# A change to a kernel

A Trainium2 kernel in raw Bass. Each change is traced through the code before it is run; then its result is given, and at the end why.

## The inputs

The reference program's inputs, by name, type and shape:

~~~text
x: float32 [4, 512, 128]
ctx_1024: float32 [4, 77, 128]
mask_BxSxS2_ff1: float32 [4, 512, 77]
mask_BxS2_bf0: bool [4, 77]
mask_BxS2_bf1: bool [4, 77]
g_xattn: float32 [4]
g_ffn: float32 [4]
L0_xattn_Wq: float32 [128, 128]
L0_xattn_bq: float32 [128]
L0_xattn_Wk: float32 [128, 128]
L0_xattn_bk: float32 [128]
L0_xattn_Wv: float32 [128, 128]
L0_xattn_bv: float32 [128]
L0_ffn_W_fc: float32 [512, 128]
L0_ffn_ln_w: float32 [512]
L0_ffn_ln_b: float32 [512]
L0_ffn_W_proj: float32 [128, 512]
L1_xattn_Wq: float32 [128, 128]
L1_xattn_bq: float32 [128]
L1_xattn_Wk: float32 [128, 128]
L1_xattn_bk: float32 [128]
L1_xattn_Wv: float32 [128, 128]
L1_xattn_bv: float32 [128]
L1_xattn_Wo: float32 [128, 128]
L1_xattn_bo: float32 [128]
L1_xattn_logit_scale: float32 [16]
L1_xattn_bias_table: float32 [257, 16]
L1_ffn_gate_w: float32 [128, 64]
L1_ffn_gate_b: float32 [64]
L1_ffn_w1: float32 [64, 128, 512]
L1_ffn_b1: float32 [64, 512]
L1_ffn_w2: float32 [64, 512, 128]
L1_ffn_b2: float32 [64, 128]
L2_xattn_ln_x_g: float32 [128]
L2_xattn_ln_x_b: float32 [128]
L2_xattn_ln_l_g: float32 [128]
L2_xattn_ln_l_b: float32 [128]
L2_xattn_qn_g: float32 [64]
L2_xattn_kn_g: float32 [64]
L2_xattn_Wq: float32 [128, 1024]
L2_xattn_Wkv: float32 [128, 2048]
L2_xattn_Wout: float32 [1024, 128]
L2_xattn_bout: float32 [128]
L2_ffn_router_w: float32 [128, 8]
L2_ffn_w1: float32 [8, 128, 352]
L2_ffn_v1: float32 [8, 128, 352]
L2_ffn_w2: float32 [8, 352, 128]
L2_ffn_bias: float32 [128]
L3_xattn_Wq: float32 [128, 128]
L3_xattn_Wk: float32 [128, 128]
L3_xattn_Wv: float32 [128, 128]
L3_xattn_Wo: float32 [128, 128]
L3_xattn_q_norm_w: float32 [8]
L3_xattn_k_norm_w: float32 [8]
L3_ffn_Wg: float32 [16, 128]
L3_ffn_We_gate: float32 [16, 64, 128]
L3_ffn_We_up: float32 [16, 64, 128]
L3_ffn_We_down: float32 [16, 128, 64]
L3_ffn_Ws_gate: float32 [256, 128]
L3_ffn_Ws_up: float32 [256, 128]
L3_ffn_Ws_down: float32 [128, 256]
L3_ffn_Wsg: float32 [1, 128]
~~~

## The kernel

This version passes the check below. Parts that the changes do not touch are left out, as marked.

~~~python
from contextlib import ExitStack, contextmanager
import concourse.bass as bass
import numpy as np
from concourse import mybir
F32 = mybir.dt.float32
BF16 = mybir.dt.bfloat16
I32 = mybir.dt.int32
U32 = mybir.dt.uint32
ALU = mybir.AluOpType
ACT = mybir.ActivationFunctionType
AX = mybir.AxisListType
B, S, D = 4, 512, 128
T = B * S
P = 128
TILES = T // P
QT = S // P
SK = 77
H, DH = 16, 8
QUAD, HQ = 4, 4
ROWS = HQ * SK
CH = 3
CR = -(-ROWS // CH)
NEG = -131072.0
LN_EPS = 1e-5
LOG_EXP = "natural_log_exp_and_others"
GELU = "gelu_and_others"
def rows_of(i):
    return min(CR, ROWS - i * CR)
# ... lines 29 to 32 left out
    def sem(self, name):
        if self.phases:
            self.phases[-1].append(self.nc.alloc_semaphore(name))
            return self.phases[-1][-1]
        return self.ctx.enter_context(self.nc.semaphore(name))
# ... lines 38 to 55 left out
    c.rowmask = c.keep("rowmask", [P, CH, 32])
# ... lines 57 to 91 left out
def layer_norm(c, name, pieces, loads=None, scratch=None, eps=LN_EPS):
# ... lines 93 to 95 left out
    with ExitStack() as ctx, c.phase():
# ... lines 97 to 103 left out
        with nc.Block() as block:
# ... lines 105 to 109 left out
            def _(pe):
                def variance(i):
                    w = pieces[i][2]
                    pe.wait_ge(squared, i + 1)
                    nc.tensor.matmul(var[:, i % 4, :w], c.mean[:, :], sq[:, i % 2, :w],
                                     start=True, stop=True).then_inc(var_ready, 1)
# ... lines 116 to 175 left out
def ternary_ffn(c, name, gate, weights, more_loads):
# ... lines 177 to 181 left out
    with ExitStack() as ctx, c.phase():
# ... lines 183 to 186 left out
        def sem(n):
            return c.sem(f"{name}_{n}")
# ... lines 189 to 210 left out
        with nc.Block() as block:
# ... lines 212 to 215 left out
            def _(pe):
                def up(n):
# ... lines 218 to 327 left out
            def _(dve):
                def normal(b):
                    dve.wait_ge(rstd_ready, b + 1)
                    nc.vector.tensor_tensor(c.xn[:, tokens(b)], CY[:, b, :], rstd[:, b % 2, :],
                                            ALU.mult).then_inc(normed, 1)
                def variance(b):
                    dve.wait_ge(mu_sq, b + 1)
                    nc.vector.scalar_tensor_tensor(out=v[:, b, :], in0=MM[:, 1, :], scalar=1.0 / NJ, in1=mu2[:, :],
                                                   op0=ALU.mult, op1=ALU.subtract).then_inc(var_made, 1)
# ... lines 337 to 426 left out
    def __init__(self, c, ctx, name, E, weight, bias=None):
        self.c, self.name, self.E, self.weight, self.bias = c, name, E, weight, bias
# ... lines 429 to 523 left out
def sorted_glu_moe(c, name, gate, more_loads):
# ... lines 525 to 529 left out
    with ExitStack() as whole, c.phase():
        def sem(n):
            return c.sem(f"{name}_{n}")
# ... lines 533 to 537 left out
        with ExitStack() as ctx:
# ... lines 539 to 541 left out
            bias = sb("bias", [P, 2])
# ... lines 543 to 552 left out
            with ExitStack() as own:
# ... lines 554 to 593 left out
                with nc.Block() as block:
# ... lines 595 to 607 left out
                    def _(pe):
                        def variance(b):
                            pe.wait_ge(squared, b + 1)
                            if b >= 2:
                                pe.wait_ge(logged, b - 1)
                            nc.tensor.matmul(VAR[:, b % 2, :], c.mean[:, :], sq[:, b % 2, :], start=True,
                                             stop=True).then_inc(var_ready, 1)
# ... lines 615 to 628 left out
                        def centre(b):
                            nc.tensor.matmul(CEN[:, b, :], c.center[:, :], c.xT[:, tokens(b)], start=True,
                                             stop=True).then_inc(centred, 1)
# ... lines 632 to 665 left out
                    def _(act):
# ... lines 667 to 671 left out
                        def scale(b):
# ... lines 673 to 675 left out
                            nc.scalar.activation(lnv[:, b % 2, :], VAR[:, b % 2, :], ACT.Ln,
                                                 bias=LN_EPS).then_inc(logged, 1)
# ... lines 678 to 706 left out
                    def _(dve):
                        def normal(b):
                            dve.wait_ge(rstd_ready, b + 1)
                            nc.vector.tensor_tensor(c.xn[:, tokens(b)], CEN[:, b, :], rstd[:, b % 2, :],
                                                    ALU.mult).then_inc(normed, 1)
# ... lines 712 to 870 left out
            with nc.Block() as block:
# ... lines 872 to 893 left out
                def _(pe):
# ... lines 895 to 899 left out
                    def up(n, at):
# ... lines 901 to 1011 left out
                def _(act):
                    def keep_rows(n):
                        act.wait_ge(rows_turned, n + 1)
                        if n >= 2:
                            act.wait_ge(v_ready, n - 1)
                        nc.scalar.copy(xsT[:, n % 2, :], XT[:, 0:P]).then_inc(xs_ready, 1)
                    def wide_part(n):
# ... lines 1019 to 1021 left out
                        nc.scalar.copy(hvT[:, n % 2, 0:2 * P], HT[:, 0, 0:2 * P]).then_inc(wide_kept, 1)
# ... lines 1023 to 1047 left out
        self.gate, self.up, self.down = (sb(n, [P, 10, P]) for n in ("Wg", "Wu", "Wd"))
# ... lines 1049 to 1058 left out
def shared_moe(c, name, gate, weights, out):
# ... lines 1060 to 1063 left out
    with ExitStack() as ctx, c.phase():
# ... lines 1065 to 1068 left out
        def sem(n):
            return c.sem(f"{name}_{n}")
# ... lines 1071 to 1084 left out
        wrows = nc.dram_tensor("weight_rows", [B - 1, E, S], F32, kind="Internal").ap()
# ... lines 1086 to 1107 left out
        with nc.Block() as block:
            @block.sync
            def _(sp):
                for b in range(1, B):
# ... lines 1112 to 1114 left out
                    rows = wrows[b - 1, :, :].rearrange("(u h) t -> h u t", h=2)
# ... lines 1116 to 1125 left out
            def _(pe):
                def variance(b):
                    pe.wait_ge(squared, b + 1)
                    if b >= 2:
                        pe.wait_ge(logged, b - 1)
                    nc.tensor.matmul(BP[:, b % 2, :], c.mean[:, :], sq[:, b % 2, :], start=True,
                                     stop=True).then_inc(var_ready, 1)
# ... lines 1133 to 1211 left out
            def _(act):
                def scale(b):
# ... lines 1214 to 1216 left out
                    nc.scalar.activation(lnv[:, b % 2, :], BP[:, b % 2, :], ACT.Ln, bias=LN_EPS).then_inc(logged, 1)
# ... lines 1218 to 1225 left out
                def keep_turned(b):
                    act.wait_ge(turned, b + 1)
                    nc.scalar.copy(wf[:, b - 1, :], Y[0:E, 1, :]).then_inc(kept, 1)
# ... lines 1229 to 1255 left out
            def _(dve):
                steps = 0
                def normal(b):
                    dve.wait_ge(rstd_ready, b + 1)
                    nc.vector.tensor_tensor(c.xn[:, tokens(b)], GU[:, b, :], rstd[:, b % 2, :],
                                            ALU.mult).then_inc(normed, 1)
# ... lines 1262 to 1404 left out
def capacity_moe(c, name, gate, ring):
# ... lines 1406 to 1409 left out
    with ExitStack() as whole, c.phase():
        def sem(n):
            return c.sem(f"{name}_{n}")
# ... lines 1413 to 1415 left out
        with ExitStack() as ctx:
# ... lines 1417 to 1428 left out
            with ExitStack() as own:
# ... lines 1430 to 1463 left out
                with nc.Block() as block:
# ... lines 1465 to 1475 left out
                    def _(pe):
                        def variance(b):
                            pe.wait_ge(squared, b + 1)
                            if b >= 2:
                                pe.wait_ge(logged, b - 1)
                            nc.tensor.matmul(VAR[:, b % 2, :], c.mean[:, :], sq[:, b % 2, :], start=True,
                                             stop=True).then_inc(var_ready, 1)
# ... lines 1483 to 1519 left out
                        def centre(b):
                            nc.tensor.matmul(CEN[:, b, :], c.center[:, :], c.xT[:, tokens(b)], start=True,
                                             stop=True).then_inc(centred, 1)
# ... lines 1523 to 1549 left out
                    def _(act):
# ... lines 1551 to 1555 left out
                        def scale(b):
# ... lines 1557 to 1559 left out
                            nc.scalar.activation(lnv[:, b % 2, :], VAR[:, b % 2, :], ACT.Ln,
                                                 bias=LN_EPS).then_inc(logged, 1)
# ... lines 1562 to 1591 left out
                    def _(dve):
                        def normal(b):
                            dve.wait_ge(rstd_ready, b + 1)
                            nc.vector.tensor_tensor(c.xn[:, tokens(b)], CEN[:, b, :], rstd[:, b % 2, :],
                                                    ALU.mult).then_inc(normed, 1)
# ... lines 1597 to 1746 left out
            with nc.Block() as block:
# ... lines 1748 to 1777 left out
                def _(pe):
# ... lines 1779 to 1784 left out
                    def up(n):
# ... lines 1786 to 1883 left out
                def _(act):
                    def keep_rows(n):
# ... lines 1886 to 1888 left out
                        nc.scalar.copy(xsT[:, n % 2, :], XT[:, n % 2, 0:P]).then_inc(xs_ready, 1)
# ... lines 1890 to 1909 left out
def latent_attention(c, name, gate):
    nc, d = c.nc, c.dram
    NP, HD, NK = 8, 64, 5
    R = B * NP
    with ExitStack() as ctx, c.phase():
# ... lines 1915 to 1918 left out
        def sem(n):
            return c.sem(f"{name}_{n}")
        cn = sb("cn", [P, B * SK])
        Wq, Wk, Wv = (sb(n, [P, NP * P]) for n in ("Wq", "Wk", "Wv"))
        Wo = sb("Wo", [P, NP, P])
        vec = sb("vec", [P, 8])
        cv = sb("cv", [P, 2])
# ... lines 1926 to 1947 left out
        TP, SP = ps("TP", [P, 2, S]), ps("SP", [P, 2, S])
# ... lines 1949 to 2013 left out
        with nc.Block() as block:
# ... lines 2015 to 2025 left out
            def _(pe):
                def centre(i):
                    src, _, w, _, _, bank, _ = PIECES[i]
                    if i == 2:
                        pe.wait_ge(ms_clipped, 3)
                    if i >= 3:
                        pe.wait_ge(n_normed, i)
                    nc.tensor.matmul(bank[:, 0:w], c.center[:, :], src, start=True, stop=True).then_inc(n_centred, 1)
                def variance(i):
                    w, bank = PIECES[i][2], PIECES[i][6]
                    pe.wait_ge(n_squared, i + 1)
                    if i >= 3:
                        pe.wait_ge(n_logged, i)
                    nc.tensor.matmul(bank[:, 0:w], c.mean[:, :], n_sq(i)[:, 0:w], start=True,
                                     stop=True).then_inc(n_var, 1)
                def project(g):
# ... lines 2042 to 2049 left out
                    nc.tensor.matmul(bank[:, 1, :], Wk[:, p * P:(p + 1) * P], c.xn[:, b * S:(b + 1) * S],
                                     start=True, stop=True).then_inc(k_ready, 1)
# ... lines 2052 to 2088 left out
                def first_values(i):
# ... lines 2090 to 2103 left out
                    mm.then_inc(v_ready, 1)
# ... lines 2105 to 2109 left out
                def maxima(g, u):
                    b, p = divmod(g, NP)
                    if u == 0:
                        pe.wait_ge(q_cast, g + 1)
                        pe.wait_ge(k_cast, g + 1)
                    if g * NK + u:
                        pe.wait_ge(s_used, g * NK + u)
                    else:
                        pe.wait_ge(c_clipped, 1)
                    if g == 1 and u == 0:
                        pe.wait_ge(negm_ready, 1)
                    if u == QT and g < NP:
                        pe.wait_ge(c_cast, p // 2 + 1)
                    if u < QT:
                        for h in range(2):
                            mm = nc.tensor.matmul(SP[:, h, :], qnb[half(h), g % 4, u * P:(u + 1) * P],
                                                  knb[half(h), g % 4, :], start=True, stop=True)
                    else:
                        for h in range(2):
                            nc.tensor.matmul(SP[:, h, 0:QT * SK].rearrange("q (t k) -> q t k", t=QT),
                                             c.onesb[half(h), :],
                                             negQ[half(h), b:b + 1, :].broadcast_to([HD, QT, SK]),
                                             start=True, stop=False, skip_group_check=True)
                        for t in range(QT):
                            for h in range(2):
                                mm = nc.tensor.matmul(SP[:, h, t * SK:(t + 1) * SK],
                                                      qnb[half(h), g % 4, t * P:(t + 1) * P],
                                                      kncb[half(h), p, b * SK:(b + 1) * SK],
                                                      start=False, stop=True, skip_group_check=True)
                    mm.then_inc(s_ready, 1)
# ... lines 2140 to 2145 left out
                def scores(r, k):
                    n, keys = width(k), keys_of(r, k)
# ... lines 2148 to 2179 left out
                def make_values(r):
# ... lines 2181 to 2183 left out
                    nc.tensor.matmul(QP[:, :], c.xn[:, b * S + j * P:b * S + (j + 1) * P],
                                     Wv[:, (g % 2) * S:(g % 2 + 1) * S], start=True, stop=True).then_inc(v_ready, 1)
# ... lines 2186 to 2289 left out
            def _(act):
                def square_x(i):
                    _, _, w, _, _, bank, _ = PIECES[i]
                    act.wait_ge(n_centred, i + 1)
                    if i >= 2:
                        act.wait_ge(n_var, i - 1)
                    nc.scalar.activation(n_sq(i)[:, 0:w], bank[:, 0:w], ACT.Square).then_inc(n_squared, 1)
# ... lines 2297 to 2311 left out
                def square_k(g):
                    act.wait_ge(k_ready, g + 1)
# ... lines 2314 to 2343 left out
                def keep_early(i):
                    act.wait_ge(v_ready, i + 1)
                    nc.scalar.copy(V[:, 0, i, :], MS[:, i, :]).then_inc(early_kept, 1)
                def keep_values(i):
                    act.wait_ge(v_ready, i + 1)
                    nc.scalar.copy(V[:, 0, i, :], KP[:, :]).then_inc(first_k, 1)
                def keep_later(i):
                    b, j = divmod(i, 2)
                    act.wait_ge(later_ready, i)
                    nc.scalar.copy(Vc[0:SK, b, j * S:(j + 1) * S], KP[0:SK, :]).then_inc(later_kept, 1)
                def exponentials(r, k):
                    n, b = width(k), r // NP
                    for h in range(2):
# ... lines 2357 to 2369 left out
                        nc.scalar.activation(prob[0:n, 2 * k + h, :], TP[0:n, h, :], ACT.Exp,
                                             bias=rowneg[0:n, b:b + 1] if k == 0 else 0.0).then_inc(p_ready, 1)
                def copy_values(r):
                    g, j = group(r), r % 4
                    act.wait_ge(v_ready, FIRST_V + r + 1)
                    nc.scalar.copy(V[:, g % 2, j, :], QP[:, :]).then_inc(v_copied, 1)
# ... lines 2376 to 2430 left out
            def _(dve):
# ... lines 2432 to 2451 left out
                def normal(i):
                    _, dst, w, _, at, bank, _ = PIECES[i]
                    dve.wait_ge(n_rooted, i + 1)
                    nc.vector.scalar_tensor_tensor(out=dst, in0=bank[:, 0:w], scalar=vec[:, at:at + 1],
                                                   in1=n_rs(i)[:, 0:w], op0=ALU.mult,
                                                   op1=ALU.mult).then_inc(n_normed, 1)
                    dve.wait_ge(n_normed, i + 1)
                    nc.vector.tensor_scalar(dst, dst, vec[:, at + 1:at + 2], None, ALU.add).then_inc(n_shifted, 1)
                def keep_raw(g):
# ... lines 2461 to 2466 left out
                    if g == 1:
                        dve.wait_ge(k_ready, 2)
# ... lines 2469 to 2481 left out
                def copy_first_values(i):
                    dve.wait_ge(v_ready, i + 1)
# ... lines 2484 to 2488 left out
                def reduce(g, u):
                    dve.wait_ge(s_ready, g * NK + u + 1)
                    if u < QT:
                        nc.vector.tensor_reduce(lat[:, g % 2, 2 * u:2 * u + 2], SP[:, :, :], AX.X, ALU.max,
                                                negate=True).then_inc(s_used, 1)
                    else:
                        nc.vector.tensor_reduce(con[:, g % 2, :].rearrange("q (t h) -> q h t", h=2),
                                                SP[:, :, 0:QT * SK].rearrange("q h (t k) -> q h t k", t=QT), AX.X,
                                                ALU.max, negate=True).then_inc(s_used, 1)
                def combine(g):
                    dve.wait_ge(s_used, g * NK + NK)
# ... lines 2500 to 2525 left out
                nc.vector.tensor_scalar(cv[:, 0:1], vec[:, 4:5], HD ** -0.5, None, ALU.mult).then_inc(prep, 1)
                nc.vector.tensor_tensor(cv[:, 1:2], vec[:, 6:7], c.gates[:, gate:gate + 1], ALU.mult).then_inc(prep, 1)
# ... lines 2528 to 2594 left out
            def _(pool):
                def cast_q(g):
                    pool.wait_ge(q_normed, g + 1)
                    nc.gpsimd.tensor_copy(qnb[:, g % 4, :], qn[:, g % 4, :]).then_inc(q_cast, 1)
# ... lines 2599 to 2649 left out
                nc.gpsimd.tensor_scalar(c.xT[:, :], c.xT[:, :], cv[:, 1:2], None, ALU.add).then_inc(prep, 1)
# ... lines 2651 to 2656 left out
class QuadTables:
    def __init__(self, c, ctx, name, wq, wk, wv, wo=None, mask=False, relbias=False, rope=False):
# ... lines 2659 to 2662 left out
        self.Wq, self.Wk, self.Wv = sb("Wq", [P, P]), sb("Wk", [P, P]), sb("Wv", [P, P])
# ... lines 2664 to 2670 left out
            self.maskT = sb("maskT", [P, B * CH, S])
# ... lines 2672 to 2685 left out
        self.k_in, self.loaded, self.tall_in = (c.sem(f"{name}_{n}") for n in ("k_in", "loaded", "tall_in"))
        self.bq_loaded = [c.sem(f"{name}_bq_loaded{i}") for i in range(3)] if relbias else []
    def load(self, sp):
        for dst, src in self.first:
            sp.dma_start(dst, src).then_inc(self.k_in, 16)
# ... lines 2691 to 2695 left out
    def load_tall(self, sp, dst, src):
        even = CR - CR % 16
        sp.dma_start(dst[0:even, :, :], src[0:even, :, :]).then_inc(self.tall_in, 16)
        sp.dma_start(dst[even:CR, :, :], src[even:CR, :, :]).then_inc(self.tall_in, 16)
# ... lines 2700 to 2706 left out
def quad_attention(c, name, gate, tables, bv=False, wo=False, mask=False, relbias=False, rope=False,
                   more_loads=None):
    nc, d = c.nc, c.dram
    with ExitStack() as ctx, c.phase():
# ... lines 2711 to 2714 left out
        def sem(n):
            return c.sem(f"{name}_{n}")
        adds = mask or relbias
        Wq, Wk, Wv, vec = tables.Wq, tables.Wk, tables.Wv, tables.vec
        k_in, loaded, tall_in, bq_loaded = tables.k_in, tables.loaded, tables.tall_in, tables.bq_loaded
        nfirst, nload = 16 * len(tables.first), 16 * len(tables.loads)
        cv = sb("cv", [P, 6])
        kT = sb("kT", [P, B * SK])
        vexp = sb("vexp", [P, B, CH * P])
        kexp = sb("kexp", [P, B, ROWS])
        kexpb = sb("kexpb", [P, B, ROWS], BF16)
        qT = sb("qT", [P, T])
        qb = sb("qb", [P, T], BF16)
# ... lines 2728 to 2730 left out
        lnd, rden, osb, on, up = (sb(n, [P, S]) for n in ("lnd", "rden", "osb", "on", "up"))
        if wo:
            Wo = tables.Wo
        if adds:
            added = sb("added", [P, QUAD, 512])
        if mask:
            maskT, maskQ = tables.maskT, tables.maskQ
            maskQb = sb("maskQb", [P, B * QT, SK], BF16)
        if relbias:
            tables.place_bias(ctx)
            biasT, biasQ, keym, rowm = tables.biasT, tables.biasQ, tables.keym, tables.rowm
            biasQb = sb("biasQb", [P, 3, QUAD * ROWS], BF16)
            negQ = sb("negQ", [P, B, SK], BF16)
            keep = sb("keep", [P, B * SK])
            rowkeep = sb("rowkeep", [P, B, 2 * CH])
# ... lines 2746 to 2753 stand in the diff
        turned = A[:, 0, 0:S // 2].bitcast(BF16)
        sq, lnv, rstd = prob[:, 0:2, :], prob[:, 2:4, :], prob[:, 4:6, :]
        (centred, squared, var_ready, logged, rstd_ready, normed) = (
            sem(n) for n in ("centred", "squared", "var_ready", "logged", "rstd_ready", "normed"))
        (k_ready, k_sq, k_ms, k_log, k_made, q_ready, q_sq, q_ms, q_log, q_rms, q_parts, q_added, q_made, q_cast,
         v_ready, v_made, consts, exp_scale, kb_made, masked, k_step, k_spread, tall_made) = (sem(n) for n in (
            "k_ready", "k_sq", "k_ms", "k_log", "k_made", "q_ready", "q_sq", "q_ms", "q_log", "q_rms", "q_parts",
            "q_added", "q_made", "q_cast", "v_ready", "v_made", "consts", "exp_scale", "kb_made", "masked", "k_step",
            "k_spread", "tall_made"))
        (s_ready, s_used, nm_turned, negm_ready, t_ready, t_added, p_ready, pv_done, den_log, den_ready, o_copied,
         o_normed, y_ready, up_ready, x_updated) = (sem(n) for n in (
            "s_ready", "s_used", "nm_turned", "negm_ready", "t_ready", "t_added", "p_ready", "pv_done", "den_log",
            "den_ready", "o_copied", "o_normed", "y_ready", "up_ready", "x_updated"))
# ... lines 2767 to 2772 stand in the diff
        with nc.Block() as block:
            if more_loads:
                @block.sync
                def _(sp):
# ... lines 2777 to 2782 left out
            def _(pe):
                def maxima(b, u):
                    t, half = u // 2, u % 2
                    bank = OD if b == 0 and half else A
                    if u == 0:
                        pe.wait_ge(q_cast, b + 1)
                        pe.wait_ge(kb_made, 1)
                    if b == 0 and u == 0 and rope:
                        pe.wait_ge(q_parts, 8)
                    if b == 0 and u == 1:
                        pe.wait_ge(logged, B)
                        if rope:
                            pe.wait_ge(q_log, B)
# ... lines 2796 to 2802 stand in the diff
                        pe.wait_ge(negm_ready, b)
                    for j in range(2):
                        g = 2 * half + j
                        out = bank[:, j, 0:ROWS]
                        if mask:
# ... lines 2808 to 2822 left out
                    mm.then_inc(s_ready, 1)
                def turn(b):
                    pe.wait_ge(s_used, (b + 1) * NU)
# ... lines 2826 to 2828 left out
                def scores(n):
                    b, i = divmod(n, CH)
                    r = rows_of(i)
                    if n:
                        pe.wait_ge(t_added if adds else p_ready, 2 * n)
                    for g in range(QUAD):
                        nc.tensor.matmul(TP[0:r, g, :], kexp[quarter(g), b, i * CR:i * CR + r],
                                         qT[quarter(g), b * S:(b + 1) * S], start=True, stop=False)
                    if i == 0:
                        pe.wait_ge(negm_ready, b + 1)
                    for g in range(QUAD):
                        nc.tensor.matmul(TP[0:r, g, :], c.sel[quarter(g), i * CR:i * CR + r],
                                         negm[quarter(g), b % 2, :], start=False, stop=True).then_inc(t_ready, 1)
                def values(n):
                    b, i = divmod(n, CH)
                    r = rows_of(i)
# ... lines 2845 to 2851 stand in the diff
                                         prob[0:r, 4 * (n % 2) + g, :], start=i == 0, stop=i == CH - 1)
                def sums(n):
                    b, i = divmod(n, CH)
                    r = rows_of(i)
                    if i == 0 and b:
                        pe.wait_ge(up_ready if wo else den_log, b)
                    for g in range(QUAD):
                        mm = nc.tensor.matmul(DEN[quarter(g), :], c.rowmask[0:r, i, :],
                                              prob[0:r, 4 * (n % 2) + g, :], start=i == 0, stop=i == CH - 1)
# ... lines 2861 to 2865 left out
                ctxall = c.ctxrep[:, :, 0:SK]
                def centre(b):
                    nc.tensor.matmul(TP[:, b, :], c.center[:, :], c.xT[:, b * S:(b + 1) * S], start=True,
                                     stop=True).then_inc(centred, 1)
                def variance(b):
                    pe.wait_ge(squared, b + 1)
                    if b >= 2:
                        pe.wait_ge(logged, b - 1)
                    nc.tensor.matmul(OD[:, b % 2, :], c.mean[:, :], sq[:, b % 2, :], start=True,
                                     stop=True).then_inc(var_ready, 1)
                def queries(b):
                    tokens = c.xn[:, b * S:(b + 1) * S]
                    pe.wait_ge(normed, b + 1)
                    nc.tensor.matmul(TP[:, b, :], Wq[:, :], tokens, start=True, stop=True).then_inc(q_ready, 1)
                def turned_queries(b):
# ... lines 2881 to 2884 left out
                    nc.tensor.matmul(A[:, b % 2, :], Wqp[:, :], c.xn[:, b * S:(b + 1) * S], start=True,
# ... lines 2886 to 2893 left out
                                     stop=True).then_inc(q_ms, 1)
                def own_values(b):
                    if rope:
# ... lines 2897 to 2903 stand in the diff
                                              start=True, stop=True)
# ... lines 2905 to 2926 stand in the diff
                    turned_queries(0)
                    variance(3)
                    squares(0)
                    queries(1)
                    turned_queries(1)
                    queries(2)
                    turned_queries(2)
                    own_values(0)
                    queries(3)
                    squares(1)
                    turned_queries(3)
                    own_values(1)
                    squares(2)
# ... lines 2940 to 2964 stand in the diff
                    scores(n)
                    if units:
                        maxima(b + 1, units[0])
                    if n:
                        values(n - 1)
                    if wo and i == 1 and b:
                        output(b - 1)
                    if units:
                        maxima(b + 1, units[1])
# ... lines 2974 to 2984 left out
            def _(act):
                def exponential(n, j):
# ... lines 2987 to 2990 left out
                    else:
                        act.wait_ge(t_ready, QUAD * n + 2 * j + 2)
# ... lines 2993 to 2997 left out
                def denominators(b):
                    act.wait_ge(pv_done, CH * b + CH)
# ... lines 3000 to 3004 left out
                    if b < B - 1:
                        nc.scalar.copy(osb[:, :], O[:, :]).then_inc(o_copied, 1)
                def raise_by(b):
                    act.wait_ge(y_ready if wo else o_normed, b + 1)
                    if b:
                        act.wait_ge(x_updated, b)
                    nc.scalar.activation(up[:, :], DEN[:, :] if wo else on[:, :], ACT.Identity, bias=cv[:, 2:3],
                                         scale=c.gates[:, gate:gate + 1]).then_inc(up_ready, 1)
                def square_x(b):
                    act.wait_ge(centred, b + 1)
                    if b >= 2:
                        act.wait_ge(var_ready, b - 1)
                    nc.scalar.activation(sq[:, b % 2, :], TP[:, b, :], ACT.Square).then_inc(squared, 1)
                def scale_x(b):
                    act.wait_ge(var_ready, b + 1)
                    if b >= 2:
                        act.wait_ge(normed, b - 1)
                    nc.scalar.activation(lnv[:, b % 2, :], OD[:, b % 2, :], ACT.Ln, bias=LN_EPS).then_inc(logged, 1)
# ... lines 3023 to 3030 stand in the diff
                act.wait_ge(k_ready, 1)
                if rope:
                    def square(b):
# ... lines 3034 to 3036 left out
                        nc.scalar.activation(rsq[:, b % 2, :], TP[:, b, :], ACT.Square).then_inc(q_sq, 1)
                    def rms(b):
                        act.wait_ge(q_ms, b + 1)
                        nc.scalar.activation(rln[:, b % 2, :], OD[:, b % 2, :], ACT.Ln,
                                             bias=DH * 1e-6).then_inc(q_log, 1)
                        act.wait_ge(q_log, b + 1)
# ... lines 3043 to 3053 stand in the diff
                    nc.scalar.activation(rden[:, 0:KV], TP[:, 3, 0:KV], ACT.Ln, bias=1e-6,
                                         scale=1.0 / DH).then_inc(k_log, 1)
                    scale_x(0)
                    act.wait_ge(k_log, 1)
                    nc.scalar.activation(osb[:, 0:KV], rden[:, 0:KV], ACT.Exp, scale=-0.5).then_inc(k_log, 1)
                    square_x(2)
                    scale_x(1)
                    square_x(3)
# ... lines 3062 to 3070 left out
                    hold(2)
                    rms(3)
                    hold(3)
                else:
                    nc.scalar.activation(kT[:, :], A[:, 0, 0:KV], ACT.Identity, bias=vec[:, 1:2]).then_inc(k_made, 1)
                    def own_queries(b):
# ... lines 3077 to 3085 stand in the diff
                    square_x(3)
                    act.wait_ge(consts, 3)
                    own_queries(0)
                    scale_x(2)
# ... lines 3090 to 3095 stand in the diff
                for n in range(N):
                    b, i = divmod(n, CH)
                    exponential(n, 0)
                    if i == 1 and b:
# ... lines 3100 to 3102 left out
                        denominators(b - 1)
                denominators(B - 1)
                raise_by(B - 1)
            @block.vector
# ... lines 3107 to 3113 stand in the diff
                        nm[:, t, 64 * half:64 * half + 64].rearrange("p (a x) -> p a x", a=2)[:, :, 0:HQ],
                        (OD if b == 0 and half else A)[:, :, 0:ROWS].rearrange("p a (h k) -> p a h k", h=HQ),
                        AX.X, ALU.max, negate=True).then_inc(s_used, 1)
                def shift(b):
                    dve.wait_ge(nm_turned, b + 1)
                    nc.vector.tensor_copy(negm[:, b % 2, :], turned).then_inc(negm_ready, 1)
                def add(n, j):
                    if not adds:
                        return
                    b, i = divmod(n, CH)
                    r, g = rows_of(i), 2 * j
                    dve.wait_ge(t_ready, QUAD * n + g + 2)
# ... lines 3126 to 3137 left out
                def normal(b):
                    dve.wait_ge(rstd_ready, b + 1)
                    nc.vector.tensor_tensor(c.xn[:, b * S:(b + 1) * S], TP[:, b, :], rstd[:, b % 2, :],
                                            ALU.mult).then_inc(normed, 1)
                dve.wait_ge(k_in, nfirst)
                nc.vector.memset(nm[:, :, :], 0.0).then_inc(consts, 1)
                if relbias:
                    dve.wait_ge(exp_scale, 1)
                    nc.vector.tensor_scalar(cv[:, 0:1], cv[:, 3:4], 4.0, DH ** -0.5, ALU.min,
                                            ALU.mult).then_inc(consts, 1)
                else:
                    nc.vector.memset(cv[:, 0:1], DH ** -0.5).then_inc(consts, 1)
                dve.wait_ge(consts, 2)
                nc.vector.tensor_tensor(cv[:, 1:2], vec[:, 0:1], cv[:, 0:1], ALU.mult).then_inc(consts, 1)
                if relbias:
                    rows = rowm[0:CR, :].rearrange("p (b i) -> p b i", b=B)
                    nc.vector.tensor_scalar(negQ[:, :, :], keym[:, :].rearrange("p (b k) -> p b k", b=B), NEG / 32,
                                            None, ALU.mult).then_inc(masked, 1)
                    nc.vector.tensor_scalar(rowkeep[0:CR, :, 0:CH], rows, -1.0, 1.0, ALU.mult,
                                            ALU.add).then_inc(masked, 1)
                    nc.vector.tensor_scalar(rowkeep[0:CR, :, CH:], rows, NEG, None, ALU.mult).then_inc(masked, 1)
# ... lines 3159 to 3163 left out
                elif rope:
                    dve.wait_ge(k_ready, 2)
# ... lines 3166 to 3173 left out
                    normal(0)
                    dve.wait_ge(k_step, 1)
                    dve.wait_ge(k_log, 2)
                    nc.vector.tensor_tensor(kT[:, :], prob[:, 6, 0:KV], osb[:, 0:KV], ALU.mult).then_inc(k_step, 1)
                else:
                    dve.wait_ge(k_made, 1)
                def spread_keys():
                    if rope:
                        dve.wait_ge(k_step, 2)
                    nc.vector.tensor_tensor(
                        kexp[:, :, :].rearrange("p b (h k) -> p b h k", h=HQ),
# ... lines 3185 to 3190 stand in the diff
                    i = b % 2
                    own = qT[:, b * S:(b + 1) * S]
                    dve.wait_ge(q_ready, (2, 4, 6, 8)[b])
                    dve.wait_ge(q_sq, b + 1)
                    nc.vector.scalar_tensor_tensor(out=own, in0=TP[:, b, :], scalar=vec[:, 6:7],
# ... lines 3196 to 3198 left out
                    nc.vector.scalar_tensor_tensor(out=rb[:, i, :], in0=A[:, i, :], scalar=vec[:, 7:8],
                                                   in1=qcs[:, 1, :], op0=ALU.mult, op1=ALU.mult).then_inc(q_parts, 1)
                def first_queries():
                    dve.wait_ge(q_parts, 2)
                    nc.vector.tensor_tensor(qT[:, 0:S], qT[:, 0:S], rb[:, 0, :], ALU.add).then_inc(q_added, 1)
                    dve.wait_ge(q_added, 1)
                    dve.wait_ge(q_rms, 1)
                    nc.vector.tensor_tensor(qT[:, 0:S], qT[:, 0:S], rr[:, 0, :], ALU.mult).then_inc(q_made, 1)
                    dve.wait_ge(q_made, 1)
                    nc.vector.tensor_copy(qb[:, 0:S], qT[:, 0:S]).then_inc(q_cast, 1)
                if not rope:
                    spread_keys()
                def spread_values(b):
                    dve.wait_ge(v_ready, b + 1)
                    for i, j in ((0, 2), (2, 3)):
                        r, n = rows_of(i), j - i
                        nc.vector.tensor_tensor(
                            vexp[0:r, b, i * P:j * P].rearrange("p (i g e) -> p i g e", i=n, g=QUAD),
# ... lines 3217 to 3224 stand in the diff
                    nc.vector.tensor_scalar(maskQb[:, :, :], maskQ[:, :, :], 1e4, -1e4, ALU.mult,
                                            ALU.add).then_inc(masked, 1)
                normal(2)
# ... lines 3228 to 3233 stand in the diff
                    parts(1)
                    parts(2)
# ... lines 3236 to 3243 stand in the diff
                                            ALU.add).then_inc(tall_made, 1)
                for b in range(B):
                    if wo and bv and b == B - 1:
# ... lines 3247 to 3257 stand in the diff
                                        c.gates[:, gate:gate + 1], ALU.mult).then_inc(consts, 1)
                shift(0)
                if relbias:
                    dve.wait_ge(tall_in, 32)
                for n in range(N):
                    b, i = divmod(n, CH)
                    units = UNITS[i] if b + 1 < B else ()
                    if mask and i == 0:
                        dve.wait_ge(tall_made, b + 1)
# ... lines 3267 to 3272 left out
                    if units and i == CH - 1:
# ... lines 3274 to 3278 left out
                nc.vector.tensor_tensor(c.xT[:, T - S:], c.xT[:, T - S:], up[:, :], ALU.add).then_inc(x_updated, 1)
                dve.wait_ge(x_updated, B)
            @block.gpsimd
            def _(pool):
                if relbias:
# ... lines 3284 to 3296 stand in the diff
                        nc.gpsimd.tensor_tensor(own, own, rb[:, b % 2, :], ALU.add).then_inc(q_added, 1)
                        pool.wait_ge(q_added, b + 1)
                        pool.wait_ge(q_rms, b + 1)
# ... lines 3300 to 3314 stand in the diff
                    nc.gpsimd.tensor_tensor(on[:, :], osb[:, :], rden[:, :], ALU.mult).then_inc(o_normed, 1)
                    pool.wait_ge(up_ready, b + 1)
                    tokens = c.xT[:, b * S:(b + 1) * S]
                    nc.gpsimd.tensor_tensor(tokens, tokens, up[:, :], ALU.add).then_inc(x_updated, 1)
def flamingo_kernel(nc, dram, out):
    with ExitStack() as ctx:
        c = Core(nc, ctx, dram)
        place_shared(c)
        with ExitStack() as until_moe:
            ring = ExpertRing(c, until_moe)
            ternary = TernaryWeights(c, until_moe)
            with ExitStack() as until_first:
                masked = QuadTables(c, until_first, "a0", "L0_Wq", "L0_Wk", "L0_Wv", mask=True)
# ... lines 3328 to 3341 left out
def shape_constants():
# ... lines 3343 to 3356 left out
    def rope(n, theta):
# ... lines 3358 to 3372 left out
def layout(i):
# ... lines 3374 to 3415 left out
    bias = a["L1_xattn_bias_table"][rel].transpose(2, 1, 0)
# ... lines 3417 to 3468 left out
~~~

## The check

Each version is built for the chip and then run in the instruction-level simulator with its race detector on. The run must end, and the outputs must be finite and agree with the reference within bounds. A version can fail by a data race, a semaphore race, a deadlock, NaN or inf, wrong values, a read of memory that it has not written, or a refusal by the build. The simulator fills memory that was never written with NaN and refuses most reads of bytes that still belong to an earlier tile.

## Change 1, to the kernel above

~~~diff
--- before.py
+++ after.py
@@ -2746,8 +2746,8 @@
         if rope:
             Wqp, Wkp, blk8, qcs, kcs = tables.Wqp, tables.Wkp, tables.blk8, tables.qcs, tables.kcs
             rsq, rln, rr, rb = (sb(n, [P, 2, S]) for n in ("rsq", "rln", "rr", "rb"))
-            v_kept, v_spread = sem("v_kept"), sem("v_spread")
-            held = (osb, up)
+        v_kept, v_spread = sem("v_kept"), sem("v_spread")
+        held = (osb, up)
         bq_cast = sem("bq_cast")
         TP, A, OD = ps("TP", [P, QUAD, 512]), ps("A", [P, 2, 512]), ps("OD", [P, 2, 512])
         O, DEN = OD[:, 0, :], OD[:, 1, :]
@@ -2767,6 +2767,7 @@
         NU = 2 * QT
         N = B * CH
         UNITS = ((0, 1, 2), (3, 4, 5), (6, 7))
+        FIRST = tuple(range(NU)) if rope else (0, 2, 1, 3, 4, 5, 6, 7)
         KV = B * SK
         def quarter(g):
             return slice(32 * g, 32 * g + 32)
@@ -2796,7 +2797,7 @@
                     if b == 0 and half == 0 and relbias and t < 3:
                         pe.wait_ge(bq_cast, t + 1)
                     if b == 0 and u >= 2:
-                        pe.wait_ge(s_used, u - 1)
+                        pe.wait_ge(s_used, FIRST.index(u - 2) + 1)
                     if b:
                         pe.wait_ge(s_used, b * NU + u)
                     if u == 0 and b:
@@ -2845,7 +2846,7 @@
                     if i == 0 and b:
                         pe.wait_ge(o_copied, b)
                     pe.wait_ge(p_ready, 2 * (n + 1))
-                    if rope and n == 0:
+                    if n == 0:
                         pe.wait_ge(v_spread, 4)
                     for g in range(QUAD):
                         nc.tensor.matmul(O[quarter(g), :], vexp[0:r, b, i * P + 32 * g:i * P + 32 * g + 32],
@@ -2897,7 +2898,7 @@
                         pe.wait_ge(q_parts, 2 * b + 1)
                         pe.wait_ge(q_sq, b + 1)
                     else:
-                        pe.wait_ge(q_cast, b + 1)
+                        pe.wait_ge(q_made, b + 1)
                     for i in range(CH):
                         mm = nc.tensor.matmul(TP[0:rows_of(i), b, i * P:(i + 1) * P],
                                               c.ctxrep[:, b, i * CR:i * CR + rows_of(i)], Wv[:, :],
@@ -2905,22 +2906,20 @@
                     if wo and bv and b == B - 1:
                         mm = nc.tensor.matmul(TP[:, b, 511:512], Wo[:, :], vec[:, 2:3], start=True, stop=True)
                     mm.then_inc(v_ready, 1)
-                for b in range(B - 1):
-                    centre(b)
-                pe.wait_ge(k_in, nfirst)
-                nc.tensor.matmul(A[:, 0, 0:KV], Wk[:, :], ctxall, start=True, stop=True).then_inc(k_ready, 1)
+                def keys():
+                    pe.wait_ge(k_in, nfirst)
+                    nc.tensor.matmul(A[:, 0, 0:KV], Wk[:, :], ctxall, start=True, stop=True).then_inc(k_ready, 1)
                 if rope:
+                    for b in range(B - 1):
+                        centre(b)
+                    keys()
                     nc.tensor.matmul(A[:, 1, 0:KV], Wkp[:, :], ctxall, start=True, stop=True).then_inc(k_ready, 1)
                     pe.wait_ge(k_sq, 1)
                     nc.tensor.matmul(TP[:, 3, 0:KV], blk8[:, :], lnd[:, 0:KV], start=True, stop=True).then_inc(k_ms, 1)
                     variance(0)
                     pe.wait_ge(k_log, 1)
                     centre(3)
-                else:
-                    centre(3)
-                    variance(0)
-                variance(1)
-                if rope:
+                    variance(1)
                     variance(2)
                     pe.wait_ge(loaded, nload)
                     queries(0)
@@ -2940,25 +2939,40 @@
                     own_values(2)
                     squares(3)
                     own_values(3)
+                    for u in FIRST:
+                        maxima(0, u)
                 else:
+                    centre(0)
+                    centre(1)
+                    keys()
+                    variance(0)
+                    centre(2)
+                    variance(1)
+                    centre(3)
                     pe.wait_ge(loaded, nload)
                     queries(0)
                     variance(2)
                     queries(1)
                     variance(3)
+                    pe.wait_ge(masked, 1)
+                    maxima(0, FIRST[0])
                     queries(2)
+                    maxima(0, FIRST[1])
+                    queries(3)
                     own_values(0)
-                    queries(3)
-                if adds:
-                    pe.wait_ge(masked, 1)
-                for u in range(NU):
-                    maxima(0, u)
-                    if not rope and u in (2, 4, 6):
-                        own_values(u // 2)
+                    maxima(0, FIRST[2])
+                    own_values(1)
+                    maxima(0, FIRST[3])
+                    own_values(2)
+                    maxima(0, FIRST[4])
+                    own_values(3)
+                    for u in FIRST[5:]:
+                        maxima(0, u)
                 turn(0)
-                pe.wait_ge(v_made, 4 if rope else 2 * B)
-                if rope:
-                    pe.wait_ge(v_kept, 4)
+                pe.wait_ge(v_made, 4)
+                pe.wait_ge(v_kept, 4)
+                if wo and bv:
+                    pe.wait_ge(consts, 4)
                 for n in range(N):
                     b, i = divmod(n, CH)
                     units = UNITS[i] if b + 1 < B else ()
@@ -3023,8 +3037,15 @@
                     act.wait_ge(logged, b + 1)
                     nc.scalar.activation(rstd[:, b % 2, :], lnv[:, b % 2, :], ACT.Exp, scale=-0.5)\
                         .then_inc(rstd_ready, 1)
+                def hold(b):
+                    act.wait_ge(v_ready, b + 1)
+                    for i, j in ((0, 2), (2, 3)):
+                        nc.scalar.copy(held[b - 2][0:rows_of(i), i * P:j * P],
+                                       TP[0:rows_of(i), b, i * P:j * P]).then_inc(v_kept, 1)
                 nc.scalar.preload_act_table_set(LOG_EXP)
                 square_x(0)
+                if not rope:
+                    square_x(1)
                 act.wait_ge(k_in, nfirst)
                 if relbias:
                     nc.scalar.activation(cv[:, 3:4], vec[:, 4:5], ACT.Exp).then_inc(exp_scale, 1)
@@ -3043,11 +3064,6 @@
                         if b >= 2:
                             act.wait_ge(q_made, b - 1)
                         nc.scalar.activation(rr[:, b % 2, :], rln[:, b % 2, :], ACT.Exp, scale=-0.5).then_inc(q_rms, 1)
-                    def hold(b):
-                        act.wait_ge(v_ready, b + 1)
-                        for i, j in ((0, 2), (2, 3)):
-                            nc.scalar.copy(held[b - 2][0:rows_of(i), i * P:j * P],
-                                           TP[0:rows_of(i), b, i * P:j * P]).then_inc(v_kept, 1)
                     nc.scalar.activation(lnd[:, 0:KV], A[:, 0, 0:KV], ACT.Square).then_inc(k_sq, 1)
                     square_x(1)
                     act.wait_ge(k_ms, 1)
@@ -3077,9 +3093,6 @@
                         act.wait_ge(q_ready, b + 1)
                         nc.scalar.activation(qT[:, b * S:(b + 1) * S], TP[:, b, :], ACT.Identity, bias=cv[:, 1:2],
                                              scale=cv[:, 0:1]).then_inc(q_made, 1)
-                        nc.scalar.activation(qb[:, b * S:(b + 1) * S], TP[:, b, :], ACT.Identity, bias=cv[:, 1:2],
-                                             scale=cv[:, 0:1]).then_inc(q_cast, 1)
-                    square_x(1)
                     scale_x(0)
                     square_x(2)
                     scale_x(1)
@@ -3090,6 +3103,8 @@
                     scale_x(3)
                     for b in range(1, B):
                         own_queries(b)
+                    hold(2)
+                    hold(3)
                 act.wait_ge(consts, 5 if wo and bv else 4)
                 if relbias:
                     act.wait_ge(masked, 3)
@@ -3107,7 +3122,7 @@
             def _(dve):
                 def reduce(b, u):
                     t, half = u // 2, u % 2
-                    dve.wait_ge(s_ready, b * NU + u + 1)
+                    dve.wait_ge(s_ready, b * NU + u + 1 if b else FIRST.index(u) + 1)
                     if b and u == 0:
                         dve.wait_ge(nm_turned, b)
                     nc.vector.tensor_reduce(
@@ -3185,6 +3200,8 @@
                         kT[:, :].rearrange("p (b a k) -> p b a k", b=B, a=1).broadcast_to([P, B, HQ, SK]),
                         c.quadmask[:, :].rearrange("p (b h k) -> p b h k", b=1, k=1).broadcast_to([P, B, HQ, SK]),
                         ALU.mult).then_inc(k_spread, 1)
+                    if not rope:
+                        normal(0)
                     dve.wait_ge(k_spread, 1)
                     nc.vector.tensor_copy(kexpb[:, :, :], kexp[:, :, :]).then_inc(kb_made, 1)
                 def parts(b):
@@ -3217,8 +3234,6 @@
                             TP[0:r, b, i * P:j * P].rearrange("p (i g e) -> p i g e", i=n, g=QUAD),
                             c.rowmask[0:r, i:j, :].rearrange("p i (g e) -> p i g e", g=1)
                             .broadcast_to([r, n, QUAD, 32]), ALU.mult).then_inc(v_made, 1)
-                if not rope:
-                    normal(0)
                 normal(1)
                 if mask:
                     dve.wait_ge(loaded, nload)
@@ -3228,6 +3243,8 @@
                 if rope:
                     dve.wait_ge(loaded, nload)
                     parts(0)
+                else:
+                    reduce(0, FIRST[0])
                 normal(3)
                 if rope:
                     first_queries()
@@ -3236,8 +3253,8 @@
                     spread_keys()
                     parts(3)
                     spread_values(0)
-                reduce(0, 0)
-                reduce(0, 1)
+                    reduce(0, FIRST[0])
+                reduce(0, FIRST[1])
                 if mask:
                     dve.wait_ge(tall_in, 32)
                     nc.vector.tensor_scalar(maskT[0:CR, 0:CH, :], maskT[0:CR, 0:CH, :], 1e4, -1e4, ALU.mult,
@@ -3247,11 +3264,11 @@
                         dve.wait_ge(v_ready, B)
                         nc.vector.tensor_tensor(cv[:, 4:5], TP[:, b, 511:512], vec[:, 3:4],
                                                 ALU.add).then_inc(consts, 1)
-                    if b == 1 or not rope:
+                    if b == 1 or b == 0 and not rope:
                         spread_values(b)
                     if b < 3:
-                        reduce(0, 2 * b + 2)
-                        reduce(0, 2 * b + 3)
+                        reduce(0, FIRST[2 * b + 2])
+                        reduce(0, FIRST[2 * b + 3])
                 if wo and bv:
                     dve.wait_ge(consts, 4)
                 nc.vector.tensor_tensor(cv[:, 2:3], cv[:, 4:5] if wo and bv else vec[:, 3:4] if wo else vec[:, 2:3],
@@ -3284,13 +3301,11 @@
                     for i in range(3):
                         pool.wait_ge(bq_loaded[i], 16)
                         nc.gpsimd.tensor_copy(biasQb[:, i:i + 1, :], biasQ[:, i:i + 1, :]).then_inc(bq_cast, 1)
-                if mask:
-                    pool.wait_ge(tall_in, 32)
-                    for b in range(1, B):
-                        pool.wait_ge(tall_made, b)
-                        rows = maskT[0:CR, b * CH:(b + 1) * CH, :]
-                        nc.gpsimd.tensor_scalar(rows, rows, 1e4, -1e4, ALU.mult, ALU.add).then_inc(tall_made, 1)
-                if rope:
+                if not rope:
+                    for b in range(B):
+                        pool.wait_ge(q_made, b + 1)
+                        nc.gpsimd.tensor_copy(qb[:, b * S:(b + 1) * S], qT[:, b * S:(b + 1) * S]).then_inc(q_cast, 1)
+                else:
                     for b in range(1, B):
                         own = qT[:, b * S:(b + 1) * S]
                         pool.wait_ge(q_parts, 2 * b + 2)
@@ -3300,15 +3315,21 @@
                         nc.gpsimd.tensor_tensor(own, own, rr[:, b % 2, :], ALU.mult).then_inc(q_made, 1)
                         pool.wait_ge(q_made, b + 1)
                         nc.gpsimd.tensor_copy(qb[:, b * S:(b + 1) * S], own).then_inc(q_cast, 1)
-                    for b in (2, 3):
-                        pool.wait_ge(v_kept, 2 * b - 2)
-                        for i, j in ((0, 2), (2, 3)):
-                            r, n = rows_of(i), j - i
-                            nc.gpsimd.tensor_tensor(
-                                vexp[0:r, b, i * P:j * P].rearrange("p (i g e) -> p i g e", i=n, g=QUAD),
-                                held[b - 2][0:r, i * P:j * P].rearrange("p (i g e) -> p i g e", i=n, g=QUAD),
-                                c.rowmask[0:r, i:j, :].rearrange("p i (g e) -> p i g e", g=1)
-                                .broadcast_to([r, n, QUAD, 32]), ALU.mult).then_inc(v_spread, 1)
+                for b in (2, 3):
+                    pool.wait_ge(v_kept, 2 * b - 2)
+                    for i, j in ((0, 2), (2, 3)):
+                        r, n = rows_of(i), j - i
+                        nc.gpsimd.tensor_tensor(
+                            vexp[0:r, b, i * P:j * P].rearrange("p (i g e) -> p i g e", i=n, g=QUAD),
+                            held[b - 2][0:r, i * P:j * P].rearrange("p (i g e) -> p i g e", i=n, g=QUAD),
+                            c.rowmask[0:r, i:j, :].rearrange("p i (g e) -> p i g e", g=1)
+                            .broadcast_to([r, n, QUAD, 32]), ALU.mult).then_inc(v_spread, 1)
+                if mask:
+                    pool.wait_ge(tall_in, 32)
+                    for b in range(1, B):
+                        pool.wait_ge(tall_made, b)
+                        rows = maskT[0:CR, b * CH:(b + 1) * CH, :]
+                        nc.gpsimd.tensor_scalar(rows, rows, 1e4, -1e4, ALU.mult, ALU.add).then_inc(tall_made, 1)
                 for b in range(B - 1):
                     pool.wait_ge(den_ready, b + 1)
                     pool.wait_ge(o_copied, b + 1)
~~~

### Trace

1. Hunks in order.
- a: `v_kept`, `v_spread`, `held = (osb, up)` exist for all variants.
- b: `FIRST`, non-rope (0,2,1,3,4,5,6,7).
- c: `maxima` batch-0 `s_used` wait goes through `FIRST.index`.
- d: `values(0)` waits `v_spread>=4` always.
- e: non-rope `own_values` waits `q_made`, not `q_cast`.
- f: PE prologue reordered; maxima interleaved; final waits `v_made 4`, `v_kept 4`, `consts 4`.
- g: `hold` shared; `square_x(1)` earlier on ACT.
- h: ACT `qb` write removed; `hold(2)`, `hold(3)` added.
- i: `reduce` wait through `FIRST`; `normal(0)` moves into `spread_keys`; reduces reordered; DVE spreads only b=0,1.
- j: Pool casts `qT` to `qb`, spreads `held` for b=2,3; mask block moves last.

2. Rope path. `FIRST` is the identity: `FIRST.index(u-2)+1 = u-1`, `FIRST.index(u)+1 = u+1`. PE order is centre 0-2, keys, Wkp, variance(0), centre(3), variance(1), variance(2), as before. The removed `if adds: pe.wait_ge(masked, 1)` now stands only in the non-rope branch; which flags each call passes is left out. DVE order is unchanged.

3. Non-rope units. PE issues u = 0,2,1,3,4,5,6,7, so `s_ready` counts 1..8 in that order; DVE reduces `FIRST[0]`, `FIRST[1]`, then FIRST[2..7], waiting 1..8. Counts agree. Banks: even u in A, odd u in OD. Waits: u=2 needs `s_used>=1` (reduce 0, A); u=3 needs index(1)+1=3; u=4 needs index(2)+1=2; u=5 needs 4; u=6 needs 5; u=7 needs index(5)+1=6. Each is the previous reader of the same banks. u=1 waits `logged>=B`, the last Ln out of OD. Each count comes from one DVE stream, so one increment meets it.

4. First write of A by maxima(0,0). The prior reader is ACT `nc.scalar.activation(kT[:, :], A[:, 0, 0:KV], ...)` incrementing `k_made`. maxima waits `kb_made`, which DVE raises after a `k_made` wait. The lines 3159-3163 for relbias are left out; `kb_made` still follows `kexp`, built from `kT`. Ordered.

5. Is `masked` ready at the earlier wait? In the mask variant DVE runs normal(1), `maskQb` (`masked`=1), normal(2). normal(1) needs variance(1), issued before the PE wait. In relbias `negQ` is raised at the top. The new `pe.wait_ge(masked, 1)` in a call with neither flag and no rope would never be met; the ACT branch and flags printed give mask, relbias and rope variants, and the other call lines are left out.

6. Deadlock trace, non-rope. ACT: sq0, sq1, kT, scale0, sq2, scale1, sq3, oq0, scale2, scale3, oq1-3, hold2, hold3. PE: c0, c1, keys, var0, c2, var1, c3, q0, var2, q1, var3, m0, q2, m2, q3, ov0, m1, ov1, m3, ov2, m4, ov3, m5-7. DVE: kexp, n0, kexpb, n1, mask, n2, r0, n3, r2, sv0, r1, r3, sv1, r4, r5, r6, r7.
- scale2 needs var2 and `normed>=1`: var2 needs sq2 (var0) and `logged>=1`. Met.
- var3 needs sq3 (c3, var1) and `logged>=2`. Met.
- m0 needs `q_cast>=1`: Pool after oq0 (`q_made` 1), after q0. In relbias Pool first does three bias casts that wait only on DMAs.
- n2 needs scale2, before r0. r0 needs m0. n3 needs scale3: var3 and `normed>=2`.
- q2 needs n2; m2 needs r0; q3 needs n3; ov0 needs `q_made>=1`; m1 needs `logged>=4`.
- r2 needs m2; sv0 needs ov0; r1 needs m1; m3 needs r1; ov1 needs oq1; r3; sv1; ov2 needs oq2; m4 needs r2; ov3 needs oq3; m5 needs r3; m6 needs r4; m7 needs r5.
With `wo and bv`, DVE at b=3 waits `v_ready>=4`, after r7; ov3 precedes. No cycle forms.

7. TP[:, b] handoffs. centre writes, ACT squares, DVE normal reads, queries waits `normed`; normal follows rstd, which follows the square through variance. own_queries is now the single reader, so `q_made>=b+1` covers ov(b). The Pool cast reads `qT` in SBUF after `q_made`, fp32 to bf16 as in rope; legal. Then b=0,1 are read by DVE (`v_made` 2 each, total 4) and b=2,3 by ACT (`v_kept` 4). `scores(0)` overwrites all four banks after both waits. `qb` for b≥1: maxima(b,0) waits `q_cast>=b+1`. `qT` readers in `scores(n)`: PE waited `q_made>=4` at ov3.

8. Bank 3 with `wo and bv`. ov3 writes `TP[:, b, 511:512]` and raises `v_ready` to 4. Two readers then wake on the same count:
- DVE: `dve.wait_ge(v_ready, B)`, then `tensor_tensor(cv[:, 4:5], TP[:, b, 511:512], ...)`.
- ACT: `hold(3)`, `act.wait_ge(v_ready, 4)`, then copies `TP[0:103, 3, 0:256]` and `TP[0:102, 3, 256:384]`.
TP[:, 3, :] is 512 fp32, one bank. DVE reads partitions 0-127, ACT 0-102: shared quadrants. Before the change DVE did both reads through `spread_values(3)`. Is there an order between the ACT copies and the DVE read? DVE's preceding waits are `s_ready` up to 8, `v_ready`, `tall_in`; m5-m7 on PE wait only `s_used` (and `bq_cast`), never `v_kept`. The DVE stream in the printed lines has no `v_kept` wait, and ACT's `consts` wait for 5 (4 without `wo and bv`) comes after the holds. The Trainium skill, "PSUM — Partial Sum Buffer", states that two different engines on one bank and quadrant collide even when both read and even at disjoint columns. The accesses are unordered. Rope has `hold(3)` already; whether rope is called with `wo and bv` is left out. The new line `if wo and bv: pe.wait_ge(consts, 4)` covers the PE overwrite of that column, replacing the cover that `v_made>=8` gave, which fits a non-rope `wo and bv` call. It does nothing for ACT against DVE.

9. `held` reuse. hold(2) writes `osb`, hold(3) writes `up`, columns 0:384, rows 103 then 102; Pool reads the same extents after `v_kept>=2`, `>=4`. Later `osb` write in denominators(0) follows `pv_done`, after values(0), which waits `v_spread>=4`. `up` write in raise_by(0) comes later on ACT with `y_ready` or `o_normed`, both downstream. Pool's epilogue reads wait `o_copied`, `up_ready`. `vexp` b=2,3 covered by `v_spread`, b=0,1 by `v_made`.

10. Moved mask block. Pool reaches it after `v_kept>=4`, which needs no `tall_made`. Count 1 comes from DVE after r2; Pool raises 2,3,4 in chain. DVE waits `tall_made>=b+1`. `v_spread` now precedes it, so values(0) is not blocked. `consts`: 1-3 early, 4 is `cv[:, 4:5]` under `wo and bv`, 5 follows a wait on 4; the PE wait is met by one increment.

11. `normal(0)` between kexp and kexpb: `k_spread` wait still guards the copy; n0 needs scale0, which follows kT on ACT. `square_x(1)` before `k_in` needs only c1, issued before keys. No space growth beyond two semaphores.

12. Weighing. No deadlock, count or unwritten read appears. The one open fault is step 8: ACT `hold(3)` and DVE's read of column 511 on TP bank 3, unordered on every schedule for a non-rope `wo and bv` call. It depends on such a call existing and on the detector treating two reads of one bank as a conflict; in time DVE arrives late, after r7. The forecast is a PSUM bank race, with a pass as the next likely result.

Verdict before the run: it fails with a data race (chance of passing: 45 in 100).

### Result

The version failed with a data race.

~~~text
PsumBankConflict: PSUM bank conflict (core 0): DVE READ(a1_TP) and the earlier Activation READ(a1_TP) both use PSUM bank 3, partitions 0-31, and nothing orders them: the earlier instruction is Activation instruction #121 and engine DVE is only synchronized with Activation instructions through #117.
Prior Instruction I-2019 : ACT TensorCopy out=[dt.float32@a1_up_set+256:[[512, 102], [1, 128]]] in=[dt.float32@a1_TP_set+1792:[[2048, 102], [1, 128]]]  update:S[a1_v_kept]++1
Current Instruction I-2173 : DVE TensorTensor wait:S[a1_v_ready]>=4 out=[dt.float32@a1_cv_set+4:[[6, 128], [1, 1]]] in=[dt.float32@a1_TP_set+2047:[[2048, 128], [1, 1]], dt.float32@a1_vec_set+3:[[8, 128], [1, 1]]] op=AluOpType.add  update:S[a1_consts]++1
~~~

## Trying a fix

Step 8 found it: Activation #121 is `hold(3)`'s second copy, offset 1792 of `a1_TP`; DVE's offset 2047 is column 511, also bank 3. `v_ready>=4` covers Activation only through #117, `own_queries(3)`. DVE must wait for all four copies: `v_kept>=4`.

~~~diff
--- before.py
+++ after.py
@@ -3263,4 +3263,5 @@
                     if wo and bv and b == B - 1:
                         dve.wait_ge(v_ready, B)
+                        dve.wait_ge(v_kept, 4)
                         nc.vector.tensor_tensor(cv[:, 4:5], TP[:, b, 511:512], vec[:, 3:4],
                                                 ALU.add).then_inc(consts, 1)
~~~

The count 4 is reached only when both copies of `hold(3)` are complete, so the column read follows #121. The holds need `v_ready` and the ACT stream before them, none of which needs the fourth or fifth `consts`, so no cycle forms. Only ACT raises `v_kept`, and no space is added. The remaining risk is a later fault in a1, in the lines left out, that the first stop hid; a pass is likely. Chance of passing: 88 in 100.

The patched version passed the check.

The patched version passed, so DVE's column read now comes after both `hold(3)` copies in the printed order. The patched version was not run on a chip. The added wait cures the fault and leaves the moved evacuation in place. The read may not run beside `hold(3)` in any case; the wait also holds back the DVE work behind it, such as `shift(0)`, until the holds are done. No other printed place needs the wait.

## Why change 1 failed

The rule comes from the Trainium skill, "PSUM — Partial Sum Buffer": two engines may not use one bank and quadrant at once, two reads at disjoint columns included. On a chip, an overlap in time raises `PSUM_COLLISION` and readers mostly get wrong data; whether these two overlap there is not run.

Before the change, ACT's last read of the bank, the `qb` write, was ordered through `q_cast`, `own_values(3)` and `v_ready`.

The trace in hindsight. Step 8 decided it. The result settles both doubts of step 12: the `a1` call has `wo and bv`, and the detector counts two reads of one bank as a conflict.

Step 8's "only `s_used` (and `bq_cast`)" is partly false: for u=5 and u=7, `half` is 1, and for u=6, `t` is 3, so m5-m7 do not wait for `bq_cast`. Step 8's "DVE did both reads through `spread_values(3)`" is loose: that call read columns 0:384, and column 511 was read by the separate `tensor_tensor` into `cv[:, 4:5]`, also on DVE. Step 8's list of DVE's preceding waits is incomplete: `rstd_ready`, among others, is waited on too, but ACT raises it before the holds. The finding is unaffected.

Steps 2, 4, 5, 6 and the non-rope inference in step 8 rested on left-out lines. The patched version's pass is consistent with steps 3 to 7 and 9 to 11.

To carry over. When a PSUM evacuation moves from one engine to another, list every remaining access by another engine to the same bank and quadrant, including single-column reads under a flag, and check that the semaphores order each such pair; waking on the same producer count does not order them.
